# A change to a kernel

A Trainium2 kernel in Tile for eight cores. Each change is traced through the code before it is run; then its result is given, and at the end why.

## The inputs

From the reference program:

~~~python
kernel_name = 'mk_decoder_postln_d1_seqx_r8_822bce'
~~~

The reference program's inputs, by name, type and shape, before any split over the cores:

~~~text
x: bfloat16 [4, 256, 256]
ctx_1024: bfloat16 [4, 256, 128]
L0_attn_wq: bfloat16 [256, 256]
L0_attn_wk: bfloat16 [256, 64]
L0_attn_wv: bfloat16 [256, 64]
L0_attn_wo: bfloat16 [256, 256]
L0_xattn_Wq: bfloat16 [128, 128]
L0_xattn_bq: bfloat16 [128]
L0_xattn_Wk: bfloat16 [128, 128]
L0_xattn_bk: bfloat16 [128]
L0_ffn_Wr: bfloat16 [8, 256]
L0_ffn_Wg: bfloat16 [8, 176, 256]
L0_ffn_Wu: bfloat16 [8, 176, 256]
L0_ffn_Wd: bfloat16 [8, 256, 176]
L0_ffn_Wsg: bfloat16 [352, 256]
L0_ffn_Wsu: bfloat16 [352, 256]
L0_ffn_Wsd: bfloat16 [256, 352]
~~~

## The kernel

This version passes the check below.

~~~python
import numpy as np
import concourse.bass as bass
from concourse import mybir
from concourse.libnrt import (
    TRN2_NUM_CORES_PER_NODE,
    PhysicalAddress,
    get_dma_mask_from_physical,
    logical_to_physical_core_id,
)
F32 = mybir.dt.float32
BF = mybir.dt.bfloat16
FH = mybir.dt.float16
ALU = mybir.AluOpType
ACTF = mybir.ActivationFunctionType
AX = mybir.AxisListType
ALL = ("core_a", "core_b", "hbm")
PAIR = ("core_a", "core_b")
def _chip(logical, node):
    first = logical - logical % 8
    return [logical_to_physical_core_id(first + r, node, trn_type="TRN2") for r in range(8)], logical % 8
def _gather_plan():
    node = range(TRN2_NUM_CORES_PER_NODE)
    alike = [logical_to_physical_core_id(k, 0, trn_type="TRN2") for k in node] == [logical_to_physical_core_id(k, 1, trn_type="TRN2") for k in node]
    return TRN2_NUM_CORES_PER_NODE * (1 if alike else 4)
def _route(arm):
    cores, rank = _chip(arm.logical, arm.node_id_4)
    masks = [get_dma_mask_from_physical(core, cores[0]) for core in cores]
    return rank, PhysicalAddress.from_phys(cores[0]), masks[rank], sum(bin(m).count("1") for m in masks[1:])
def input_shard_spec():
    return {
        "x": (PAIR, None, None),
        "ctx_1024": (PAIR, None, None),
        "L0_ffn_Wg": (ALL, None, None),
        "L0_ffn_Wu": (ALL, None, None),
        "L0_ffn_Wd": (ALL, None, None),
        "L0_ffn_Wsg": (ALL, None),
        "L0_ffn_Wsu": (ALL, None),
        "L0_ffn_Wsd": ("hbm", PAIR),
    }
def _constants():
    return _masks().transpose(1, 0, 2).reshape(128, 256)
def _masks():
    out = np.zeros((2, 128, 2, 64), np.float32)
    key, i = np.arange(128)[:, None], np.arange(64)[None, :]
    for h in range(2):
        out[h, :, 0] = -30000.0 * (key > 64 * h + i)
        out[h, :, 1] = -30000.0 * (128 + key > 64 * (3 - h) + i)
    return (out.view(np.uint32) >> 16).astype(np.uint16).reshape(2, 128, 128)
def kernel(tc, ins, outs):
    nc = tc.nc
    with (
        tc.sbuf_pool(name="sb", bufs=1) as sb,
        tc.psum_pool(name="ps", bufs=1) as ps,
        tc.manual_schedule(),
    ):
        _body(tc, nc, sb, ps, ins, outs[0])
def _body(tc, nc, sb, ps, ins, out):
    cst_d = nc.inline_tensor(_constants(), name="cst")
    bank = ps.tile([128, 8, 512], F32, name="bank")
    def pt(b, shape, dt=F32, n=1, at=0):
        size = int(np.prod(shape[1:]))
        v = bank[0:shape[0], b:b + n].rearrange("p b n -> p (b n)")
        if dt != F32:
            v = v.bitcast(dt)
        v = v[:, at:at + size]
        if len(shape) > 2:
            names = "abcde"[:len(shape) - 1]
            v = v.rearrange(f"p ({' '.join(names)}) -> p {' '.join(names)}", **{k: int(s) for k, s in zip(names, shape[1:])})
        return v
    mtab = sb.tile([128, 2, 128], BF, name="mtab")
    xn = sb.tile([128, 2, 256], BF, name="xn")
    wk = sb.tile([128, 2, 64], BF, name="wk")
    wq = sb.tile([128, 2, 256], BF, name="wq")
    wv = sb.tile([128, 2, 64], BF, name="wv")
    gun = sb.tile([110, 2, 2, 256], BF, name="gun")
    dn = sb.tile([128, 2, 2, 88], BF, name="dn")
    dns = sb.tile([128, 88], BF, name="dns")
    ctx = sb.tile([128, 2, 128], BF, name="ctx")
    xw = sb.tile([128, 2, 128], BF, name="xw")
    xb = sb.tile([128, 1], BF, name="xb")
    wo = sb.tile([128, 2, 256], BF, name="wo")
    wr = sb.tile([8, 256], BF, name="wr")
    nc.sync.dma_start(out=xn[:], in_=ins["x"][0].rearrange("(t p) d -> p t d", p=128))
    nc.scalar.dma_start(out=wk[:], in_=ins["L0_attn_wk"][:, :].rearrange("(c p) n -> p c n", p=128))
    nc.sync.dma_start(out=wq[:], in_=ins["L0_attn_wq"][:, :].rearrange("(c p) n -> p c n", p=128))
    nc.scalar.dma_start(out=mtab[:].rearrange("p h n -> p (h n)"), in_=cst_d[:, :].bitcast(BF))
    nc.sync.dma_start(out=ctx[:], in_=ins["ctx_1024"][0].rearrange("(t p) c -> p t c", p=128))
    nc.scalar.preload_act_table(ACTF.Exp)
    nc.sync.dma_start(out=xw[:, 0], in_=ins["L0_xattn_Wq"][:, :])
    nc.sync.dma_start(out=xw[:, 1], in_=ins["L0_xattn_Wk"][:, :])
    nc.sync.dma_start(out=wv[:], in_=ins["L0_attn_wv"][:, :].rearrange("(c p) n -> p c n", p=128))
    idb = sb.tile([128, 128], BF, name="idb")
    jk = sb.tile([128, 512], BF, name="jk")
    mhalf = sb.tile([128, 1], F32, name="mhalf")
    idh = sb.tile([128, 128], FH, name="idh")
    vaug = sb.tile([128, 2, 8, 9], BF, name="vaug")
    p0 = sb.tile([128, 8, 4, 128], BF, name="p0")
    p1 = sb.tile([128, 8, 4, 128], BF, name="p1")
    every = sb.tile([128, 8, 256], BF, name="every")
    cen = sb.tile([128, 2, 256], FH, name="cen")
    nc.gpsimd.memset(idb[:], 1.0)
    nc.gpsimd.affine_select(out=idb[:], in_=idb[:], compare_op=ALU.is_equal, fill=0.0, base=0, pattern=[[-1, 128]], channel_multiplier=1)
    for u, (we, ws) in enumerate((("L0_ffn_Wg", "L0_ffn_Wsg"), ("L0_ffn_Wu", "L0_ffn_Wsu"))):
        nc.sync.dma_start(out=gun[0:88, u], in_=ins[we][0].rearrange("(j p) d -> p j d", p=88))
        nc.gpsimd.dma_start(out=gun[88:110, u], in_=ins[ws][:, :].rearrange("(j p) d -> p j d", p=22))
    nc.gpsimd.dma_start(out=xb[:], in_=ins["L0_xattn_bq"][:].unsqueeze(1))
    for s in range(2):
        nc.gpsimd.dma_start(out=wo[64 * s:64 * s + 64], in_=ins["L0_attn_wo"][128 * s:128 * s + 128, :].rearrange("(c p) n -> p c n", p=64))
    for c in range(2):
        nc.sync.dma_start(out=dn[:, c], in_=ins["L0_ffn_Wd"][0, c * 128:(c + 1) * 128, :].rearrange("p (j f) -> p j f", j=2))
    nc.sync.dma_start(out=dns[:], in_=ins["L0_ffn_Wsd"][:, :])
    nc.gpsimd.dma_start(out=wr[:], in_=ins["L0_ffn_Wr"][:, :])
    nc.vector.memset(jk[:], 0.0)
    nc.vector.memset(mhalf[:], -0.5)
    rmask = sb.tile([128, 4], F32, name="rmask")
    rmf = sb.tile([128, 4, 128], BF, name="rmf")
    nc.vector.tensor_reduce(rmask[:], idb[:].rearrange("p (g r d) -> p r g d", g=4, r=4), AX.XY, ALU.add)
    nc.vector.tensor_copy(rmf[:], rmask[:].unsqueeze(2).to_broadcast([128, 4, 128]))
    nc.vector.tensor_copy(idh[:], idb[:])
    nc.vector.memset(vaug[:], 1.0)
    nc.vector.memset(p1[:, :, :, 0:64], 0.0)
    nc.gpsimd.memset(cen[:], -1.0 / 256)
    pid = nc.vector.partition_id()
    half = pid % 2
    nmsk = sb.tile([128, 2, 64], BF, name="nmsk")
    def warm(dst, n, cols=512):
        for _ in range(n):
            nc.tensor.matmul(dst[:, 0:cols], lhsT=jk[:, 0:128], rhs=jk[:, 0:cols], start=True, stop=True)
    xT = sb.tile([128, 2, 256], BF, name="xT")
    xTq = sb.tile([128, 2, 128], BF, name="xTq")
    jb = pt(7, [128, 512])
    warm(jb, 4)
    xt_ps = [pt(2, [128, 256], BF), pt(3, [128, 256], BF)]
    for c in range(2):
        for t in range(2):
            nc.tensor.transpose(xt_ps[c][:, t * 128:(t + 1) * 128], xn[:, t, c * 128:(c + 1) * 128], idb[:])
    warm(jb, 1)
    wkd = sb.tile([128, 2, 8, 4, 8], BF, name="wkd")
    msk = sb.tile([128, 2, 64], BF, name="msk")
    nc.vector.tensor_copy(wkd[:].rearrange("p c g r d -> p (c g) r d"),
                          wk[:].rearrange("p c (g d) -> p (c g) d", d=8).unsqueeze(2).to_broadcast([128, 16, 4, 8]))
    nc.scalar.copy(xT[:, 0], xt_ps[0])
    nc.vector.tensor_copy(xT[:, 1], xt_ps[1])
    nc.vector.tensor_copy(xTq[:, :, 0:64], xT[:, :, bass.ds(half * 64, 64)])
    nc.vector.tensor_copy(xTq[:, :, 64:128], xT[:, :, bass.ds(192 - half * 64, 64)])
    kT = sb.tile([128, 2, 256], BF, name="kT")
    qT = sb.tile([128, 2, 128], BF, name="qT")
    qx = sb.tile([128, 2, 4, 128], BF, name="qx")
    k_ps = [pt(4, [128, 256]), pt(5, [128, 256])]
    q_ps = [pt(0, [128, 256]), pt(1, [128, 256])]
    def qproj(t):
        for c in range(2):
            nc.tensor.matmul(q_ps[t], lhsT=wq[:, c, t * 128:(t + 1) * 128], rhs=xT[:, c], start=c == 0, stop=c == 1)
    def kproj(t):
        for c in range(2):
            nc.tensor.matmul(k_ps[t], lhsT=wkd[:, c, 4 * t:4 * t + 4].rearrange("p g r d -> p (g r d)"), rhs=xT[:, c], start=c == 0, stop=c == 1)
        nc.scalar.copy(kT[:, t], k_ps[t])
    def qcopy(t):
        nc.vector.tensor_copy(qT[:, t, 0:64], q_ps[t][:, bass.ds(half * 64, 64)])
        nc.vector.tensor_copy(qT[:, t, 64:128], q_ps[t][:, bass.ds(192 - half * 64, 64)])
    def qmask(t):
        nc.vector.tensor_tensor(qx[:, t], qT[:, t:t + 1].to_broadcast([128, 4, 128]), rmf[:], ALU.mult)
    qproj(0)
    kproj(0)
    qproj(1)
    kproj(1)
    qcopy(0)
    qmask(0)
    nc.vector.tensor_copy(nmsk[:].rearrange("p s q -> p (s q)"), mtab[:, bass.ds(half, 1)].rearrange("p o n -> p (o n)"))
    qcopy(1)
    for t in range(2):
        nc.gpsimd.tensor_tensor(cen[:, t, t * 128:(t + 1) * 128], cen[:, t, t * 128:(t + 1) * 128], idh[:], ALU.add)
    nc.gpsimd.tensor_scalar(msk[:], nmsk[:], -1.0, None, ALU.is_ge)
    scale = 1.0 / np.sqrt(8.0)
    def e0(s, ga):
        nc.scalar.activation(p0[:, ga:ga + 2].rearrange("p g r q -> p (g r q)"), s.rearrange("p g n -> p (g n)"), ACTF.Exp, scale=scale)
    def s0(b0, ga, masked=True, exp=True):
        s = pt(b0, [128, 2, 512], n=2)
        for i in range(2):
            if masked:
                nc.tensor.matmul(s[:, i].rearrange("p (r q) -> p r q", r=4)[:, :, 0:64], lhsT=idb[:], rhs=nmsk[:, 0:1].to_broadcast([128, 4, 64]),
                                 start=True, stop=False, skip_group_check=True)
        for i in range(2):
            g = ga + i
            t, b = g // 4, 32 * (g % 4)
            nc.tensor.matmul(s[:, i], lhsT=kT[b:b + 32, t, 0:128], rhs=qx[b:b + 32, t].rearrange("p r q -> p (r q)"),
                             start=not masked, stop=True, skip_group_check=masked)
        if exp:
            e0(s, ga)
        return s
    def s1_mask(s, masked):
        for i in masked:
            nc.tensor.matmul(s[:, i], lhsT=idb[:], rhs=nmsk[:, 1:2].to_broadcast([128, 8, 64]), start=True, stop=False, skip_group_check=True)
    def s1(s, ga, masked):
        for i in range(2):
            for t in range(2):
                b = 32 * ((ga + i) % 4)
                nc.tensor.matmul(s[:, i, t * 256:(t + 1) * 256], lhsT=kT[b:b + 32, t, 128:256], rhs=qx[b:b + 32, t, :, 64:128],
                                 start=i not in masked, stop=True, skip_group_check=i in masked)
    def m0(ga, eng):
        dst = p0[:, ga:ga + 2, :, 0:64].rearrange("p g r q -> p (g r) q")
        eng.tensor_tensor(dst, dst, msk[:, 0:1].to_broadcast([128, 8, 64]), ALU.mult)
    def m1(ga, i, eng):
        dst = p1[:, ga + i:ga + i + 5:4, :, 64:128]
        eng.tensor_tensor(dst, dst, msk[:, 1:2].unsqueeze(1).to_broadcast([128, 2, 4, 64]), ALU.mult)
    def e1(s, ga, i):
        dst = p1[:, ga + i:ga + i + 5:4, :, 64:128]
        nc.scalar.activation(dst, s[:, i].rearrange("p (t r q) -> p t r q", t=2, r=4), ACTF.Exp, scale=scale)
    po = [pt(6, [128, 16, 9]), pt(5, [128, 16, 9])]
    begun = set()
    def pv(g, kt):
        c = (g % 4) // 2
        src = p1 if kt else p0
        for r in range(4):
            slot = ((g // 4) * 2 + g % 2) * 4 + r
            nc.tensor.matmul(po[c][:, slot, :], lhsT=src[:, g, r, :], rhs=vaug[:, kt, g, :], start=c not in begun, stop=True, skip_group_check=True)
            begun.add(c)
    y = sb.tile([128, 2, 16, 8], FH, name="y")
    rec = sb.tile([128, 2, 16], F32, name="rec")
    yT = sb.tile([128, 2, 128], FH, name="yT")
    yt_ps = [pt(6, [128, 128], FH), pt(5, [128, 128], FH)]
    def ytr(c):
        nc.tensor.transpose(yt_ps[c], y[:, c].rearrange("p h d -> p (h d)"), idh[:])
        (nc.vector.tensor_copy if c else nc.scalar.copy)(yT[:, c], yt_ps[c])
    s0(6, 0, False)
    cT = sb.tile([128, 256], BF, name="cT")
    gT = sb.tile([128, 2, 128], BF, name="gT")
    g0 = sb.tile([128, 1], F32, name="g0")
    tq = sb.tile([128, 2, 256], BF, name="tq")
    ct_ps = pt(2, [128, 256], BF)
    g_ps = pt(3, [128, 128])
    g0_ps = pt(3, [128, 1], at=128)
    t_ps = pt(3, [128, 256], at=256)
    for t in range(2):
        nc.tensor.transpose(ct_ps[:, t * 128:(t + 1) * 128], ctx[:, t], idb[:])
    nc.tensor.matmul(g_ps, lhsT=xw[:, 0], rhs=xw[:, 1], start=True, stop=True)
    nc.tensor.matmul(g0_ps, lhsT=xw[:, 1], rhs=xb[:], start=True, stop=True)
    qmask(1)
    s0(0, 4)
    nc.vector.tensor_copy(cT[:], ct_ps)
    nc.vector.tensor_copy(gT[:, 0], g_ps)
    nc.vector.tensor_tensor(gT[:, 1], g_ps, gT[:, 0], ALU.subtract)
    nc.vector.tensor_copy(g0[:], g0_ps)
    m0(0, nc.gpsimd)
    wmg = sb.tile([128, 880], BF, name="wmg")
    wmd = sb.tile([88, 640], BF, name="wmd")
    wag = sb.tile([128, 8, 880], BF, name="wag")
    wad = sb.tile([88, 8, 640], BF, name="wad")
    woT = sb.tile([128, 512], BF, name="woT")
    sC = pt(4, [128, 2, 512], n=2)
    s1_mask(sC, (1,))
    for i in range(2):
        nc.tensor.matmul(t_ps, lhsT=gT[:, i], rhs=cT[:], start=i == 0, stop=i == 1)
    s1(sC, 0, (1,))
    gu_ps = pt(2, [128, 2, 2, 2, 110], BF)
    for c in range(2):
        for u in range(2):
            for j in range(2):
                nc.tensor.transpose(gu_ps[:, c, u, j], gun[:, u, j, c * 128:(c + 1) * 128], idb[0:110, 0:110])
    sD = s0(0, 2, False, False)
    nc.vector.tensor_scalar(tq[:, 0], t_ps, g0[:], None, ALU.add)
    nc.vector.scalar_tensor_tensor(tq[:, 1], t_ps, g0[:], tq[:, 0], ALU.add, ALU.subtract)
    e1(sC, 0, 0)
    e1(sC, 0, 1)
    e0(sD, 2)
    nc.vector.tensor_copy(wmg[:], gu_ps.rearrange("p c u j f -> p (c u j f)"))
    v_ps = pt(7, [128, 2, 64], at=264)
    for t in range(2):
        for c in range(2):
            nc.tensor.matmul(v_ps[:, t], lhsT=xT[:, c, t * 128:(t + 1) * 128], rhs=wv[:, c], start=c == 0, stop=c == 1)
    wot_ps = pt(7, [128, 512], BF)
    for d in range(2):
        for c in range(2):
            nc.tensor.transpose(wot_ps[:, d * 256 + c * 128:d * 256 + (c + 1) * 128], wo[:, c, d * 128:(d + 1) * 128], idb[:])
    nc.vector.tensor_copy(vaug[:, :, :, 0:8], v_ps.rearrange("p t (g d) -> p t g d", d=8))
    nmax = sb.tile([128, 2], F32, name="nmax")
    en_ps = [pt(6, [128, 256]), pt(3, [128, 256])]
    for m in range(2):
        for i in range(2):
            nc.tensor.matmul(en_ps[m], lhsT=tq[:, i, m * 128:(m + 1) * 128], rhs=cT[:], start=i == 0, stop=i == 1)
    for m in range(2):
        nc.vector.tensor_reduce(nmax[:, m:m + 1], en_ps[m], AX.X, ALU.max, negate=True)
    ex = sb.tile([128, 2, 256], FH, name="ex")
    esum = sb.tile([128, 2], F32, name="esum")
    erec = sb.tile([128, 2], F32, name="erec")
    cenr = sb.tile([128, 2, 256], FH, name="cenr")
    for m in range(2):
        nc.scalar.activation(ex[:, m], en_ps[m], ACTF.Exp, bias=nmax[:, m:m + 1], accum_out=esum[:, m:m + 1])
    wrT = sb.tile([128, 2, 8], BF, name="wrT")
    wr_ps = pt(2, [128, 2, 8], BF)
    for c in range(2):
        nc.tensor.transpose(wr_ps[:, c], wr[:, c * 128:(c + 1) * 128], idb[0:8, 0:8])
    nc.vector.tensor_copy(wrT[:], wr_ps)
    s0(4, 6, False)
    nc.vector.tensor_copy(woT[:], wot_ps)
    sF = pt(0, [128, 2, 512], n=2)
    s1_mask(sF, (1,))
    s1(sF, 2, (1,))
    for g in (0, 1, 4, 5):
        pv(g, 0)
    e1(sF, 2, 0)
    e1(sF, 2, 1)
    nc.scalar.preload_act_table(ACTF.Silu)
    nc.vector.reciprocal(erec[:], esum[:])
    for m in range(2):
        nc.vector.tensor_scalar(cenr[:, m], cen[:, m], erec[:, m:m + 1], None, ALU.mult)
    with tc.collective(replica_groups=[list(range(8))], shared_outs=[wag[:]], sems=1) as cc:
        inc = cc.remote_dma_broadcast_einops(wag[:], wmg[:], remote_sem=cc.sems[0], repeat="R p f -> S p R f")
        cc.wait_inc(cc.sems[0], inc, acquire=[wag[:]])
    m1(0, 0, nc.gpsimd)
    m0(2, nc.gpsimd)
    wg_all = wag[:].rearrange("p r (c u j f) -> p r c u j f", c=2, u=2, j=2)
    wd_all = wad[:, :, 0:512].rearrange("p r (j d) -> p r j d", j=2)
    nc.gpsimd.memset(every[:], 0.0)
    for g in (0, 4, 1, 5):
        pv(g, 1)
    r1_ps = pt(7, [128, 256])
    for c in range(2):
        nc.tensor.matmul(r1_ps[:, c * 128:(c + 1) * 128], lhsT=xTq[:, c], rhs=idb[:], start=c == 0, stop=False, skip_group_check=True)
    attc = sb.tile([128, 2, 256], FH, name="attc")
    at_ps = [pt(3, [128, 256]), pt(2, [128, 256])]
    for n in range(2):
        for m in range(2):
            nc.tensor.matmul(at_ps[n], lhsT=ex[:, m, n * 128:(n + 1) * 128], rhs=cenr[:, m], start=m == 0, stop=m == 1)
    nc.vector.reciprocal(rec[:, 0], po[0][:, :, 8])
    m0(6, nc.vector)
    nc.vector.tensor_tensor(y[:, 0], po[0][:, :, 0:8], rec[:, 0].unsqueeze(2).to_broadcast([128, 16, 8]), ALU.mult)
    m1(2, 0, nc.vector)
    nc.vector.tensor_tensor(attc[:, 0], at_ps[0], cen[:, 0], ALU.add)
    nc.vector.tensor_tensor(attc[:, 1], at_ps[1], cen[:, 1], ALU.add)
    for g, kt in ((2, 0), (3, 0), (6, 0), (7, 0)):
        pv(g, kt)
    ytr(0)
    for g, kt in ((2, 1), (6, 1), (3, 1), (7, 1)):
        pv(g, kt)
    m2 = sb.tile([128, 2, 256], FH, name="m2")
    m2_ps = [pt(4, [128, 256]), pt(0, [128, 256])]
    nc.vector.reciprocal(rec[:, 1], po[1][:, :, 8])
    nc.vector.tensor_tensor(y[:, 1], po[1][:, :, 0:8], rec[:, 1].unsqueeze(2).to_broadcast([128, 16, 8]), ALU.mult)
    r2t_ps = pt(2, [128, 2, 128])
    r2_ps = pt(3, [128, 256])
    def rmm1(c):
        nc.tensor.matmul(r1_ps, lhsT=yT[:, c], rhs=wo[:, c], start=False, stop=c == 1, skip_group_check=True)
    def rmm2(c):
        nc.tensor.matmul(r2_ps, lhsT=yT[:, c], rhs=m2[:, c], start=False, stop=c == 1, skip_group_check=True)
    def rmm2t(c):
        for m in range(2):
            nc.tensor.matmul(r2t_ps[:, m], lhsT=m2[:, c, m * 128:(m + 1) * 128], rhs=yT[:, c], start=False, stop=c == 1, skip_group_check=True)
    for c in range(2):
        for d in range(2):
            nc.tensor.matmul(m2_ps[c], lhsT=woT[:, d * 256 + c * 128:d * 256 + (c + 1) * 128], rhs=attc[:, d], start=d == 0, stop=d == 1)
        nc.scalar.copy(m2[:, c], m2_ps[c])
    for c in range(2):
        nc.tensor.matmul(r2_ps, lhsT=xTq[:, c], rhs=attc[:, c], start=c == 0, stop=False, skip_group_check=True)
    ytr(1)
    for m in range(2):
        for c in range(2):
            nc.tensor.matmul(r2t_ps[:, m], lhsT=attc[:, c, m * 128:(m + 1) * 128], rhs=xTq[:, c], start=m + c == 0, stop=False, skip_group_check=True)
    rmm1(0)
    rmm1(1)
    rmm2(0)
    rmm2(1)
    rmm2t(0)
    rmm2t(1)
    d_ps = pt(6, [88, 5, 128], BF)
    for j in range(2):
        for c in range(2):
            nc.tensor.transpose(d_ps[:, 2 * j + c], dn[:, c, j], idb[:])
    nc.tensor.transpose(d_ps[:, 4], dns[:], idb[:])
    x2T = sb.tile([128, 2, 128], FH, name="x2T")
    sq = sb.tile([128, 256], BF, name="sq")
    var2 = sb.tile([128, 1], F32, name="var2")
    st = sb.tile([128, 6], F32, name="st")
    mv = sb.tile([128, 2], F32, name="mv")
    e1v = sb.tile([128, 1], F32, name="e1v")
    v2 = sb.tile([128, 1], F32, name="v2")
    e3 = sb.tile([128, 1], F32, name="e3")
    rstd = sb.tile([128, 1], F32, name="rstd")
    nc.vector.bn_stats(st[:], r1_ps)
    nc.scalar.activation(sq[:], r2_ps, ACTF.Square, scale=1.0 / 16, accum_out=var2[:])
    nc.scalar.copy(x2T[:], r2t_ps)
    nc.scalar.copy(wmd[:], d_ps.rearrange("p j d -> p (j d)"))
    nc.vector.bn_aggr(mv[:], st[:])
    nc.vector.tensor_scalar(e1v[:], mv[:, 1:2], 1e-5, 1e-5, ALU.add, ALU.mult)
    nc.vector.tensor_scalar(v2[:], var2[:], e1v[:], None, ALU.add)
    nc.gpsimd.tensor_tensor(rstd[:], v2[:], mhalf[:], ALU.pow)
    with tc.collective(replica_groups=[list(range(8))], shared_outs=[wad[:]], sems=1) as cc:
        inc = cc.remote_dma_broadcast_einops(wad[:], wmd[:], remote_sem=cc.sems[0], repeat="R p f -> S p R f")
        cc.wait_inc(cc.sems[0], inc, acquire=[wad[:]])
    sg = sb.tile([128, 10, 176], BF, name="sg")
    hh = sb.tile([128, 10, 176], BF, name="hh")
    hs = hh[:, 8:10].rearrange("p s f -> p (s f)")
    wts = sb.tile([128, 8], F32, name="wts")
    dg = sb.tile([128, 4, 128], FH, name="dg")
    hT = sb.tile([88, 8, 2, 128], BF, name="hT")
    hsT = sb.tile([88, 4, 128], BF, name="hsT")
    dn_ps = r2_ps
    def gate(s, e):
        if e < 8:
            for c in range(2):
                nc.tensor.matmul(s[:, 0:352], lhsT=x2T[:, c], rhs=wg_all[:, e, c, :, :, 0:88], start=c == 0, stop=c == 1)
        else:
            for u in range(2):
                for c in range(2):
                    nc.tensor.matmul(s[:, 176 * u:176 * u + 176], lhsT=x2T[:, c], rhs=wg_all[:, 4 * (e - 8):4 * (e - 8) + 4, c, u, :, 88:110],
                                     start=c == 0, stop=c == 1)
    def gates(b, e):
        s = pt(b, [128, 2, 512], n=2)
        for i in range(2):
            gate(s[:, i], e + i)
        return s
    def silu(s, e):
        nc.scalar.activation(sg[:, e:e + 2], s[:, :, 0:176], ACTF.Silu, scale=rstd[:])
    def glu(s, e):
        nc.vector.tensor_tensor(hh[:, e:e + 2], sg[:, e:e + 2], s[:, :, 176:352], ALU.mult)
    def gluw(s, e):
        nc.vector.scalar_tensor_tensor(hh[:, e], sg[:, e], wts[:, e:e + 1], s[:, e % 2, 176:352], ALU.mult, ALU.mult)
    def tr(b, r0):
        t = pt(b, [88, 4, 128])
        for i in range(2):
            for j in range(2):
                nc.tensor.matmul(t[:, 2 * i + j], lhsT=hh[:, r0 + i, j * 88:(j + 1) * 88], rhs=dg[:, r0 + i] if r0 < 4 else idb[:], start=True, stop=True)
        return t
    def cp(t, r0, eng):
        eng(hT[:, r0:r0 + 2].rearrange("p r j q -> p (r j) q"), t)
    def down(r0):
        for i in range(2):
            for j in range(2):
                nc.tensor.matmul(dn_ps, lhsT=hT[:, r0 + i, j], rhs=wd_all[:, r0 + i, j], start=False,
                                 stop=(r0 + i == 7 and j == 1), skip_group_check=True)
    lg_ps = pt(2, [128, 8], at=256)
    for c in range(2):
        nc.tensor.matmul(lg_ps, lhsT=x2T[:, c], rhs=wrT[:, c], start=c == 0, stop=c == 1)
    s89 = gates(0, 8)
    s01 = gates(4, 0)
    s23 = gates(6, 2)
    top = sb.tile([128, 8], F32, name="top")
    dif = sb.tile([128, 8], F32, name="dif")
    sel = sb.tile([128, 8], F32, name="sel")
    th = sb.tile([128, 8], F32, name="th")
    den = sb.tile([128, 8], F32, name="den")
    ee = sb.tile([128, 8], F32, name="ee")
    ssum = sb.tile([128, 1], F32, name="ssum")
    nc.vector.max(top[:], lg_ps)
    nc.vector.tensor_scalar(dif[:], lg_ps, top[:, 0:1], 0.5, ALU.subtract, ALU.mult)
    nc.vector.tensor_scalar(sel[:], lg_ps, top[:, 1:2], None, ALU.is_ge)
    s45 = pt(1, [128, 2, 512], n=2)
    gate(s45[:, 1], 5)
    nc.vector.tensor_scalar(e3[:], v2[:], 1e-5, None, ALU.mult)
    nc.scalar.activation(th[:], dif[:], ACTF.Tanh, scale=rstd[:])
    silu(s89, 8)
    silu(s01, 0)
    silu(s23, 2)
    nc.vector.tensor_scalar(den[:], th[:], -1.0, 1.0, ALU.mult, ALU.add)
    nc.vector.reciprocal(den[:], den[:])
    nc.vector.scalar_tensor_tensor(ee[:], th[:], 1.0, den[:], ALU.add, ALU.mult, accum_out=ssum[:])
    glu(s89, 8)
    nc.vector.reciprocal(ssum[:], ssum[:])
    nc.vector.scalar_tensor_tensor(wts[:], ee[:], ssum[:], sel[:], ALU.mult, ALU.mult)
    glu(s01, 0)
    for e in (2, 3):
        nc.gpsimd.tensor_scalar(dg[:, e], idh[:], wts[:, e:e + 1], None, ALU.mult)
    for e in (0, 1):
        nc.vector.tensor_scalar(dg[:, e], idh[:], wts[:, e:e + 1], None, ALU.mult)
    glu(s23, 2)
    hs_ps = pt(0, [88, 4, 128])
    for f in range(4):
        nc.tensor.matmul(hs_ps[:, f], lhsT=hs[:, 88 * f:88 * f + 88], rhs=idb[:], start=True, stop=True)
    gate(s45[:, 0], 4)
    s67 = gates(4, 6)
    nc.scalar.copy(hsT[:], hs_ps)
    silu(s45, 4)
    silu(s67, 6)
    t01 = tr(6, 0)
    t23 = tr(7, 2)
    for f in range(4):
        nc.tensor.matmul(dn_ps, lhsT=hsT[:, f], rhs=wad[:, 2 * f:2 * f + 2, 512:640], start=False, stop=False, skip_group_check=True)
    for e in (4, 5):
        gluw(s45, e)
    cp(t01, 0, nc.scalar.copy)
    t45 = tr(0, 4)
    for e in (6, 7):
        gluw(s67, e)
    cp(t23, 2, nc.vector.tensor_copy)
    down(0)
    cp(t45, 4, nc.scalar.copy)
    t6 = pt(4, [88, 2, 128])
    t7 = pt(5, [88, 2, 128])
    for e, t in ((6, t6), (7, t7)):
        for j in range(2):
            nc.tensor.matmul(t[:, j], lhsT=hh[:, e, j * 88:(j + 1) * 88], rhs=idb[:], start=True, stop=True)
    down(2)
    nc.vector.tensor_copy(hT[:, 6], t6)
    nc.scalar.copy(hT[:, 7], t7)
    down(4)
    down(6)
    st3 = sb.tile([128, 6], F32, name="st3")
    mv3 = sb.tile([128, 2], F32, name="mv3")
    std3 = sb.tile([128, 1], F32, name="std3")
    rs3 = sb.tile([128, 1], F32, name="rs3")
    ctr = sb.tile([128, 256], FH, name="ctr")
    res = sb.tile([128, 256], BF, name="res")
    nc.scalar.preload_act_table(ACTF.Sqrt)
    nc.vector.bn_stats(st3[:], dn_ps)
    nc.vector.bn_aggr(mv3[:], st3[:])
    nc.scalar.activation(std3[:], mv3[:, 1:2], ACTF.Sqrt, bias=e3[:])
    nc.vector.tensor_scalar(ctr[:], dn_ps, mv3[:, 0:1], None, ALU.subtract)
    nc.vector.reciprocal(rs3[:], std3[:])
    nc.vector.tensor_scalar(res[:], ctr[:], rs3[:], None, ALU.mult)
    ob = out[:, :, :].rearrange("b (k p) d -> p b k d", p=64)
    nc.sync.dma_start(out=ob[:, 0, 0], in_=res[0:64])
    nc.scalar.dma_start(out=ob[:, 0, 3], in_=res[64:128])
    arms = _gather_plan()
    with tc.collective(replica_groups=[list(range(8))], shared_outs=[every[:]], sems=1) as cc:
        (recv,) = cc.sems
        for arm in tc.SwitchCoreId([mybir.EngineType.Pool], n=arms):
            rank, dst, mask, total = _route(arm)
            if rank == 0:
                cc.wait_entry_barrier(synchronizes=[every[:]])
                cc.wait_inc(recv, total, acquire=[every[:]])
            else:
                cc.remote_dma(every[:, rank], res[:], remote_sem=recv, pid=dst.pnc, routing_id=dst.rid, dma_engine_mask=mask)
    ev = every[:].rearrange("p (b h) d -> p b h d", h=2)
    nc.sync.dma_start(out=out[:, 64:192, :].rearrange("b p d -> p b d"), in_=ev[:, :, 1])
    nc.scalar.dma_start(out=ob[:, 1:4, 0], in_=ev[0:64, 1:4, 0])
    nc.sync.dma_start(out=ob[:, 1:4, 3], in_=ev[64:128, 1:4, 0])
~~~

## The check

Each version is built for the chip and then run in the instruction-level simulator with its race detector on. The run must end, and the outputs must be finite and agree with the reference within bounds. A version can fail by a data race, a semaphore race, a deadlock, NaN or inf, wrong values, a read of memory that it has not written, or a refusal by the build. The simulator fills memory that was never written with NaN and refuses most reads of bytes that still belong to an earlier tile. Tile gives a tile its slot at its first write; tiles of one tag take their slots in the order in which the code first writes them, while other ready work may be reordered; a deadlock over slots is found when the kernel is built.

## Change 1, to the kernel above

~~~diff
--- before.py
+++ after.py
@@ -32,7 +32,7 @@
         "ctx_1024": (PAIR, None, None),
         "L0_ffn_Wg": (ALL, None, None),
         "L0_ffn_Wu": (ALL, None, None),
-        "L0_ffn_Wd": (ALL, None, None),
+        "L0_ffn_Wd": (PAIR, "hbm", None),
         "L0_ffn_Wsg": (ALL, None),
         "L0_ffn_Wsu": (ALL, None),
         "L0_ffn_Wsd": ("hbm", PAIR),
@@ -73,8 +73,7 @@
     wq = sb.tile([128, 2, 256], BF, name="wq")
     wv = sb.tile([128, 2, 64], BF, name="wv")
     gun = sb.tile([110, 2, 2, 256], BF, name="gun")
-    dn = sb.tile([128, 2, 2, 88], BF, name="dn")
-    dns = sb.tile([128, 88], BF, name="dns")
+    dn = sb.tile([128, 480], BF, name="dn")
     ctx = sb.tile([128, 2, 128], BF, name="ctx")
     xw = sb.tile([128, 2, 128], BF, name="xw")
     xb = sb.tile([128, 1], BF, name="xb")
@@ -106,12 +105,12 @@
     nc.gpsimd.dma_start(out=xb[:], in_=ins["L0_xattn_bq"][:].unsqueeze(1))
     for s in range(2):
         nc.gpsimd.dma_start(out=wo[64 * s:64 * s + 64], in_=ins["L0_attn_wo"][128 * s:128 * s + 128, :].rearrange("(c p) n -> p c n", p=64))
-    for c in range(2):
-        nc.sync.dma_start(out=dn[:, c], in_=ins["L0_ffn_Wd"][0, c * 128:(c + 1) * 128, :].rearrange("p (j f) -> p j f", j=2))
-    nc.sync.dma_start(out=dns[:], in_=ins["L0_ffn_Wsd"][:, :])
+    nc.sync.dma_start(out=dn[:, 0:352].rearrange("p (e f) -> p e f", e=2), in_=ins["L0_ffn_Wd"][:, :, :].rearrange("e p f -> p e f"))
+    nc.sync.dma_start(out=dn[:, 352:440], in_=ins["L0_ffn_Wsd"][:, :])
     nc.gpsimd.dma_start(out=wr[:], in_=ins["L0_ffn_Wr"][:, :])
     nc.vector.memset(jk[:], 0.0)
     nc.vector.memset(mhalf[:], -0.5)
+    nc.vector.memset(dn[:, 440:480], 0.0)
     rmask = sb.tile([128, 4], F32, name="rmask")
     rmf = sb.tile([128, 4, 128], BF, name="rmf")
     nc.vector.tensor_reduce(rmask[:], idb[:].rearrange("p (g r d) -> p r g d", g=4, r=4), AX.XY, ALU.add)
@@ -243,9 +242,9 @@
     nc.vector.tensor_copy(g0[:], g0_ps)
     m0(0, nc.gpsimd)
     wmg = sb.tile([128, 880], BF, name="wmg")
-    wmd = sb.tile([88, 640], BF, name="wmd")
+    wmd = sb.tile([128, 512], BF, name="wmd")
     wag = sb.tile([128, 8, 880], BF, name="wag")
-    wad = sb.tile([88, 8, 640], BF, name="wad")
+    wad = sb.tile([128, 8, 4, 128], BF, name="wad")
     woT = sb.tile([128, 512], BF, name="woT")
     sC = pt(4, [128, 2, 512], n=2)
     s1_mask(sC, (1,))
@@ -310,8 +309,6 @@
     m1(0, 0, nc.gpsimd)
     m0(2, nc.gpsimd)
     wg_all = wag[:].rearrange("p r (c u j f) -> p r c u j f", c=2, u=2, j=2)
-    wd_all = wad[:, :, 0:512].rearrange("p r (j d) -> p r j d", j=2)
-    nc.gpsimd.memset(every[:], 0.0)
     for g in (0, 4, 1, 5):
         pv(g, 1)
     r1_ps = pt(7, [128, 256])
@@ -362,11 +359,9 @@
     rmm2(1)
     rmm2t(0)
     rmm2t(1)
-    d_ps = pt(6, [88, 5, 128], BF)
-    for j in range(2):
-        for c in range(2):
-            nc.tensor.transpose(d_ps[:, 2 * j + c], dn[:, c, j], idb[:])
-    nc.tensor.transpose(d_ps[:, 4], dns[:], idb[:])
+    d_ps = pt(6, [128, 4, 128], BF)
+    for k, f in enumerate((0, 128, 256, 352)):
+        nc.tensor.transpose(d_ps[:, k], dn[:, f:f + 128], idb[:])
     x2T = sb.tile([128, 2, 128], FH, name="x2T")
     sq = sb.tile([128, 256], BF, name="sq")
     var2 = sb.tile([128, 1], F32, name="var2")
@@ -385,14 +380,13 @@
     nc.vector.tensor_scalar(v2[:], var2[:], e1v[:], None, ALU.add)
     nc.gpsimd.tensor_tensor(rstd[:], v2[:], mhalf[:], ALU.pow)
     with tc.collective(replica_groups=[list(range(8))], shared_outs=[wad[:]], sems=1) as cc:
-        inc = cc.remote_dma_broadcast_einops(wad[:], wmd[:], remote_sem=cc.sems[0], repeat="R p f -> S p R f")
+        inc = cc.remote_dma_broadcast_einops(wad[:].rearrange("p r k n -> p r (k n)"), wmd[:], remote_sem=cc.sems[0], repeat="R p f -> S p R f")
         cc.wait_inc(cc.sems[0], inc, acquire=[wad[:]])
     sg = sb.tile([128, 10, 176], BF, name="sg")
     hh = sb.tile([128, 10, 176], BF, name="hh")
     hs = hh[:, 8:10].rearrange("p s f -> p (s f)")
     wts = sb.tile([128, 8], F32, name="wts")
-    dg = sb.tile([128, 4, 128], FH, name="dg")
-    hT = sb.tile([88, 8, 2, 128], BF, name="hT")
+    hT = sb.tile([128, 4, 3, 128], BF, name="hT")
     hsT = sb.tile([88, 4, 128], BF, name="hsT")
     dn_ps = r2_ps
     def gate(s, e):
@@ -415,19 +409,16 @@
         nc.vector.tensor_tensor(hh[:, e:e + 2], sg[:, e:e + 2], s[:, :, 176:352], ALU.mult)
     def gluw(s, e):
         nc.vector.scalar_tensor_tensor(hh[:, e], sg[:, e], wts[:, e:e + 1], s[:, e % 2, 176:352], ALU.mult, ALU.mult)
-    def tr(b, r0):
-        t = pt(b, [88, 4, 128])
-        for i in range(2):
-            for j in range(2):
-                nc.tensor.matmul(t[:, 2 * i + j], lhsT=hh[:, r0 + i, j * 88:(j + 1) * 88], rhs=dg[:, r0 + i] if r0 < 4 else idb[:], start=True, stop=True)
+    def tr(b, q):
+        t = pt(b, [128, 3, 128])
+        h = hh[:, 2 * q:2 * q + 2].rearrange("p e f -> p (e f)")
+        for k, n in enumerate((128, 128, 96)):
+            nc.tensor.matmul(t[0:n, k], lhsT=h[:, 128 * k:128 * k + n], rhs=idb[:], start=True, stop=True)
         return t
-    def cp(t, r0, eng):
-        eng(hT[:, r0:r0 + 2].rearrange("p r j q -> p (r j) q"), t)
-    def down(r0):
-        for i in range(2):
-            for j in range(2):
-                nc.tensor.matmul(dn_ps, lhsT=hT[:, r0 + i, j], rhs=wd_all[:, r0 + i, j], start=False,
-                                 stop=(r0 + i == 7 and j == 1), skip_group_check=True)
+    def down(q):
+        for k in range(3):
+            n = 128 if k < 2 else 96
+            nc.tensor.matmul(dn_ps, lhsT=hT[0:n, q, k], rhs=wad[0:n, 2 * q:2 * q + 2, k], start=False, stop=q + k == 5, skip_group_check=True)
     lg_ps = pt(2, [128, 8], at=256)
     for c in range(2):
         nc.tensor.matmul(lg_ps, lhsT=x2T[:, c], rhs=wrT[:, c], start=c == 0, stop=c == 1)
@@ -457,12 +448,10 @@
     glu(s89, 8)
     nc.vector.reciprocal(ssum[:], ssum[:])
     nc.vector.scalar_tensor_tensor(wts[:], ee[:], ssum[:], sel[:], ALU.mult, ALU.mult)
-    glu(s01, 0)
+    for e in range(2):
+        gluw(s01, e)
     for e in (2, 3):
-        nc.gpsimd.tensor_scalar(dg[:, e], idh[:], wts[:, e:e + 1], None, ALU.mult)
-    for e in (0, 1):
-        nc.vector.tensor_scalar(dg[:, e], idh[:], wts[:, e:e + 1], None, ALU.mult)
-    glu(s23, 2)
+        gluw(s23, e)
     hs_ps = pt(0, [88, 4, 128])
     for f in range(4):
         nc.tensor.matmul(hs_ps[:, f], lhsT=hs[:, 88 * f:88 * f + 88], rhs=idb[:], start=True, stop=True)
@@ -472,28 +461,23 @@
     silu(s45, 4)
     silu(s67, 6)
     t01 = tr(6, 0)
-    t23 = tr(7, 2)
+    t23 = tr(7, 1)
     for f in range(4):
-        nc.tensor.matmul(dn_ps, lhsT=hsT[:, f], rhs=wad[:, 2 * f:2 * f + 2, 512:640], start=False, stop=False, skip_group_check=True)
+        nc.tensor.matmul(dn_ps, lhsT=hsT[:, f], rhs=wad[0:88, 2 * f:2 * f + 2, 3], start=False, stop=False, skip_group_check=True)
     for e in (4, 5):
         gluw(s45, e)
-    cp(t01, 0, nc.scalar.copy)
-    t45 = tr(0, 4)
+    nc.scalar.copy(hT[:, 0], t01)
+    t45 = tr(0, 2)
     for e in (6, 7):
         gluw(s67, e)
-    cp(t23, 2, nc.vector.tensor_copy)
+    nc.vector.tensor_copy(hT[:, 1], t23)
     down(0)
-    cp(t45, 4, nc.scalar.copy)
-    t6 = pt(4, [88, 2, 128])
-    t7 = pt(5, [88, 2, 128])
-    for e, t in ((6, t6), (7, t7)):
-        for j in range(2):
-            nc.tensor.matmul(t[:, j], lhsT=hh[:, e, j * 88:(j + 1) * 88], rhs=idb[:], start=True, stop=True)
+    nc.scalar.copy(hT[:, 2], t45)
+    down(1)
+    t67 = tr(4, 3)
+    nc.vector.tensor_copy(hT[:, 3], t67)
     down(2)
-    nc.vector.tensor_copy(hT[:, 6], t6)
-    nc.scalar.copy(hT[:, 7], t7)
-    down(4)
-    down(6)
+    down(3)
     st3 = sb.tile([128, 6], F32, name="st3")
     mv3 = sb.tile([128, 2], F32, name="mv3")
     std3 = sb.tile([128, 1], F32, name="std3")
~~~

### Trace

1. The diff, in order.
- Spec: `L0_ffn_Wd` goes from `(ALL, None, None)` to `(PAIR, "hbm", None)`.
- `dn` becomes `[128, 480]`; `dns` goes.
- Loads: Wd into `dn[:, 0:352]`, Wsd into `dn[:, 352:440]`, and a new vector memset of `dn[:, 440:480]`.
- `wmd` is `[128, 512]`, `wad` is `[128, 8, 4, 128]`.
- `wd_all` is removed, and so is `nc.gpsimd.memset(every[:], 0.0)`.
- `d_ps` in bank 6 takes four transposes; the broadcast destination is a flattened view of `wad`.
- `dg` and `cp` go, `hT` is `[128, 4, 3, 128]`, `tr` and `down` work per expert pair.
- Experts 0 to 3 use `gluw`; the tail is reordered around `t01`, `t23`, `t45`, `t67`.

2. Sharding. Is the new Wd shard what the loads expect? The old shard held one expert of `[256, 176]` on each of eight ranks. Four-way PAIR on dimension 0 gives 2 experts, and two-way "hbm" on dimension 1 gives 128 rows, so the shard is `[2, 128, 176]`. The view `"e p f -> p e f"` is `[128, 2, 176]`, equal to `dn[:, 0:352]` split with e=2. Sizes agree.

3. Rank order. The kept Wsd path has `("hbm", PAIR)` and reads ranks `2 * f:2 * f + 2` for quarter f, so rank is 2·pair + hbm, and hbm selects the 128-column half of the output. `down(q)` reads `wad[0:n, 2 * q:2 * q + 2, k]`: ranks 2q and 2q+1 hold experts 2q and 2q+1 for the two halves. For q=0 these are ranks 0 and 1, for q=2 ranks 4 and 5, for q=3 ranks 6 and 7. The free size is 2·128 = 256, that of `dn_ps`. This closes.

4. Transposes of `dn`. The starts are 0, 128, 256 and 352. Windows 0 and 1 hold features 0 to 255. Window 2 spans 256 to 383: 96 Wd features and 32 Wsd ones. Window 3 spans 352 to 479: 88 Wsd features and 40 zeros from the new memset. All 480 columns have a writer. `d_ps` uses 512 bf16 elements, 1 KiB of bank 6, and `wmd` receives 512 columns. `down` takes only 96 rows of window 2, and the shared matmul only `wad[0:88, ..., 3]`, so the extra rows never enter a sum.

5. Broadcast. The flattened `wad` is `[128, 8, 512]` and `wmd` is `[128, 512]`, matching `"R p f -> S p R f"`. The increment and `cc.wait_inc(cc.sems[0], inc, acquire=[wad[:]])` are kept, so the semaphore side is unchanged.

6. New `tr`. For k=0, 1, 2 the lhsT columns are 0:128, 128:256, 256:352; the outputs are 128, 128 and 96 partitions, 384 fp32 columns in one bank. Does the full copy `nc.scalar.copy(hT[:, 0], t01)` read unwritten PSUM at partitions 96 to 127, columns 256 to 383? In bank 6, `s23` wrote columns 0:352 on all partitions, and `s0(6, 0, False)` earlier wrote all 512. Bank 7 has the second half of both. Bank 0 was filled by `sF`, bank 4 by `sC` and `s0(4, 6, False)`. The bytes are stale but finite and belong to the same tile `bank`. They land in `hT` rows 96 to 127 of k=2, while `down` uses `hT[0:n, q, k]` with n=96. This closes.

7. PSUM flags. The three matmuls of `tr` each use start=True with nothing accumulating in their bank. The Trainium skill's PSUM page says such a start clears the written bits of the whole bank, not its data, so earlier slices survive. `dn_ps` is in bank 3, which `tr` never touches; `tr` uses banks 6, 7, 0 and 4. Its group ends at `stop=q + k == 5`, true only for q=3, k=2, the last matmul.

8. Weighting. Experts 0 to 3 were weighted through `dg`; now `gluw` multiplies by `wts[:, e:e + 1]`. `wts` is written before `gluw(s01, 0)` on the vector engine. `s[:, e % 2, ...]` gives 0, 1, 0, 1. There is one PSUM tensor input, and `sg` is in SBUF, so the operands are legal. Every `hh` row has a writer before its `tr`, and all four pairs now use `idb`.

9. Bank reuse. `tr(4, 3)` writes bank 4, where `s67[:, 0]` is read by `gluw(s67, 6)`. The same matmul needs `hh[:, 6]`, written by that instruction, so data dependence orders it. `t45` in bank 0 follows the copy of `hs_ps`, tracked as an overlap on `bank`. No race appears.

10. The removed memset of `every`. Who writes `every` now? The only remaining writer is `cc.remote_dma(every[:, rank], res[:], ...)` sent to `pid=dst.pnc`, and `dst` is `PhysicalAddress.from_phys(cores[0])`. So ranks 1 to 7 write slots 1 to 7 in rank 0's SBUF. Rank 0 reads `ev[:, :, 1]`, slots 1, 3, 5, 7, and `ev[..., 1:4, 0]`, slots 2, 4, 6: all received; slot 0 is not read. Rank 0 is clean.

11. Ranks 1 to 7. The three closing DMAs stand outside `tc.SwitchCoreId`, so every core issues them. On rank 1 the switch arm sends its `res` away, and no rank writes to rank 1's `every`. `nc.sync.dma_start(out=out[:, 64:192, :]..., in_=ev[:, :, 1])` there reads slots 1, 3, 5, 7 with no local or remote writer. Rank 4 and rank 7 are the same. Formerly those bytes were zeros. Does any other line fill them? `every` occurs only in its declaration, the collective and `ev`; none fills it. The simulator's fill is NaN, so the DMAs carry NaN into `out` on seven cores.

12. Weighing. The reworked down projection agrees in shape, rank and weight. The lost zero fill is certain on every schedule: seven cores copy never-written bytes to the output tensor. The tile has a declared writer through the collective, so a build refusal is not indicated by the printed lines. The read of unwritten bytes shows itself as NaN in an output; a separate report of the unwritten read is the nearest alternative. The forecast is failure by NaN, with some room for a check confined to rank 0's output.

Verdict before the run: it produces NaN or inf (chance of passing: 14 in 100).

### Result

The version read memory that it had not written, or went out of bounds.

~~~text
concourse.bass_interp.WorkerFailure: Worker process crashed during simulation: 3 (exit code 1), 4 (exit code 1), 6 (exit code 1)
Worker 3 raised RuntimeError: Attempt to read data for sbuf tensor every_131 (id: 25) accessed memory that's uninitialized
(The other workers' errors are in this exception's `raised`, and on stderr.)
~~~

## Trying a fix

Steps 10 and 11 found it: the removed `nc.gpsimd.memset(every[:], 0.0)` leaves `every` unwritten on ranks 1 to 7, whose closing DMAs read it. Worker 3's line names tensor `every_131` (id: 25) as uninitialized; the crash list adds 4 and 6. The memset belongs back in its old place.

~~~diff
--- before.py
+++ after.py
@@ -310,4 +310,5 @@
     m0(2, nc.gpsimd)
     wg_all = wag[:].rearrange("p r (c u j f) -> p r c u j f", c=2, u=2, j=2)
+    nc.gpsimd.memset(every[:], 0.0)
     for g in (0, 4, 1, 5):
         pv(g, 1)
~~~

The memset writes all eight slots on every core before the closing DMAs, as in the passing kernel. No space is added. The reworked down projection ran under no completed check, so wrong values or a second unwritten read may still be hidden; its shapes, ranks and weights agree on paper, which makes a pass likely. Chance of passing: 88 in 100.

The patched version passed the check.

The run confirms that the change passes with the memset back; it was not run on a chip. The patch cures the fault: every core's closing DMAs now read bytes written on that core. It gives up one line of the change, the removal of Pool's fill, and keeps the reworked down projection. Rank 0 needs no fill for slots 1 to 7, which its peers write.

## Why change 1 failed

The rule is the check's: a `dma_start` read of SBUF bytes that neither the core itself nor a peer's send has written fails, on whichever core it happens. Before the change, the local zero fill protected the closing DMAs on ranks 1 to 7. Those zeros land in rows of `out` where the reference's values cannot stand, so only rank 0's output can match it. A chip would likely copy stale bytes there without the fill (not run).

The trace in hindsight. Failure and cause were forecast rightly; the form was not. Steps 10 and 11 decided it.

Step 11 is false in "so the DMAs carry NaN into `out` on seven cores": the simulator refused the read, so nothing was carried. Step 12 is false for the same reason in "seven cores copy never-written bytes to the output tensor" and in "shows itself as NaN in an output", and so its forecast of NaN missed; the separate report that it called "the nearest alternative" is what came.

The doubt about "a check confined to rank 0's output" is settled: other workers' reads are checked too. The patched version, which differs by the memset alone, passes, so the reworked down projection in steps 2 to 9 holds in the simulator.

To carry over. When a zero fill of a gather buffer is removed, check each core that reads the buffer, not only the receiver: here the pushes go to rank 0 alone, while the closing DMAs run on all eight.
